# Expert-gated attention block, causal grouped-query attention, expert-gated block again

A Trainium2 kernel in raw Bass, and a series of changes to it. Each change is traced through the code, then its result is given.

The residual `m.x` stays in SBUF while `program` runs `ffn`, `attention` and `ffn` again, each with one instruction stream per engine. `attention` walks 128 units, one per batch item and head; each unit has four causal score blocks, taken from block 3 down to block 0. The tensor engine makes projections and scores, the vector engine takes row maxima and low halves, and the scalar engine makes exponentials and high halves. SP transposes the probabilities by DMA, gpsimd casts them, and the tensor engine attends four slots later and applies the dense weights. Counting semaphores such as `s_ready`, `s_max`, `e_done`, `p_lo` and `aw.lo_pool` order the engines and guard reuses of PSUM banks and SBUF buffers.

## The inputs

The reference program's inputs, by name, type and shape:

~~~text
L0_attn_x: float32 [8, 512, 256]
L0_attn_w_q: float32 [256, 2048]
L0_attn_w_kv: float32 [256, 1024]
L0_attn_w_dense: float32 [2048, 256]
L0_ffn_sim_matrix: float32 [256, 16]
L0_ffn_gates: float32 [16]
L0_ffn_q_proj: float32 [16, 256, 128]
L0_ffn_k_proj: float32 [16, 256, 128]
L0_ffn_v_proj: float32 [16, 256, 128]
L0_ffn_o_proj: float32 [16, 128, 256]
~~~

## The kernel

This version passes the check below. Parts that the changes do not touch are left out, as marked.

~~~python
import math
from contextlib import ExitStack
import concourse.bass as bass
from concourse import mybir
ALU = mybir.AluOpType
ACT = mybir.ActivationFunctionType
AX = mybir.AxisListType
F32 = mybir.dt.float32
F32R = mybir.dt.float32r
BF16 = mybir.dt.bfloat16
F16 = mybir.dt.float16
P = 128
B, SEQ, C = 8, 512, 256
CK = C // P
QT = SEQ // P
TILES = B * QT
E, H = 16, 128
HEADS, GROUPS, D = 16, 4, 128
PER = HEADS // GROUPS
LN_EPS = 1e-5
NORM_MIN = 1e-12
SCALE = float(H) ** -0.5
MASKED = -1e30
BIGGEST = 3e38
QKV = 3 * H
OG = E // 2
WIDE = QKV + 2 * E
RING = 4
STAGE_MIX, MIX_IN_FLIGHT = 10, 4
STAGE_OUT, OUT_IN_FLIGHT = 4, 2
AHEAD = 3
LATE_OUT = 7
EARLY_LO = (14, 15)
ON_POOL = (5, 7, 13)
class Resident:
    pass
def reach(eng, sem, value):
    if not isinstance(value, int) or value > 0:
        eng.wait_ge(sem, value)
def settle(eng):
    eng.nop(nofuse=True)
# ... lines 42 to 45 left out
def as_f32(ap):
    return ap.bitcast(F32)
HL = 2
K_COLS = GROUPS * D
Q_COLS = 1024
EARLY = 8
LATE = 4
class AttentionWeights:
    def __init__(self, nc, ctx, w_q, w_kv, w_dense):
# ... lines 55 to 62 left out
        self.loaded = [ctx.enter_context(nc.semaphore(f"aw_loaded{i}")) for i in range(EARLY)]
        self.hi = ctx.enter_context(nc.semaphore("aw_hi"))
        self.lo = ctx.enter_context(nc.semaphore("aw_lo"))
        self.lo_pool = ctx.enter_context(nc.semaphore("aw_lo_pool"))
# ... lines 67 to 71 left out
    def place(self, nc, at, small):
        first = nc.alloc_sbuf_tensor_at("early_stage0", [P, 3, Q_COLS], F32, offset=at)
        second = nc.alloc_sbuf_tensor_at("early_stage1", [P, 2, Q_COLS], F32, offset=at + 4 * self.words())
        self.raw = [small[:, 2], small[:, 3], first[:, 0, 0:K_COLS], first[:, 0, K_COLS:], first[:, 1], first[:, 2],
                    second[:, 0], second[:, 1]]
        self.z0 = small[:, 0:2].rearrange("p a (b c) -> p (a b) c", c=C)
        self.first_end, self.second_end = 12 * Q_COLS, 4 * self.words() + 8 * Q_COLS
        self.early, self.end = {}, {}
        for name, shape in self.shapes().items():
            size = 4 * math.prod(shape[1:])
            if name != "kT":
                self.early[name] = nc.alloc_sbuf_tensor_at(f"early_{name}", shape, F32R, offset=at)
            at += size
            self.end[name] = at
    def parts(self, n, dst=None, stage=None):
        _, name, k, col, width = self.pieces[n]
        dst = self.early[name] if dst is None else dst
        stage = self.raw[n] if n < EARLY else stage[:, (n - EARLY) % (LATE - 1)]
        return stage[:, 0:width], dst[:, 0, k, col:col + width], dst[:, 1, k, col:col + width]
    def wait_loaded(self, eng, n):
        eng.wait_ge(self.loaded[n % EARLY], 16 * (n // EARLY + 1))
    def split_hi(self, act, n, dst=None, stage=None):
        raw, hi, _ = self.parts(n, dst, stage)
        self.wait_loaded(act, n)
        act.activation(hi, raw, ACT.Copy).then_inc(self.hi, 1)
    def split_lo(self, dve, n):
        raw, hi, lo = self.parts(n)
        dve.wait_ge(self.hi, n + 1)
        dve.tensor_tensor(lo, raw, as_f32(hi), ALU.subtract).then_inc(self.lo, 1)
    def split_lo_pool(self, pool, n, dst=None, stage=None):
        raw, hi, lo = self.parts(n, dst, stage)
        pool.wait_ge(self.hi, n + 1)
        pool.tensor_tensor(lo, raw, as_f32(hi), ALU.subtract).then_inc(self.lo_pool, 1)
class Constants:
    def __init__(self, nc, ctx, m):
        def sb(n, shape):
            return ctx.enter_context(nc.sbuf_tensor(n, shape, F32))
        def sem(n):
            return ctx.enter_context(nc.semaphore(n))
# ... lines 111 to 125 left out
    def fill(self, pool, ones):
        m, filled = self.m, self.filled
        pool.memset(ones, 1.0).then_inc(filled, 1)
        pool.memset(m.power[:], -0.5).then_inc(filled, 1)
        pool.memset(m.ident[:], 0.0).then_inc(filled, 1)
        pool.memset(m.causal[:], 0.0).then_inc(filled, 1)
        pool.iota(m.rank_i[:], pattern=[[-1, E]], base=E, channel_multiplier=0).then_inc(filled, 1)
        pool.wait_ge(filled, 5)
        pool.affine_select(out=m.ident[:], in_=m.ident[:], compare_op=ALU.not_equal, fill=1.0, base=0,
                           pattern=[[-1, P]], channel_multiplier=1).then_inc(filled, 1)
        pool.affine_select(out=m.causal[:, SEQ - P:], in_=m.causal[:, SEQ - P:], compare_op=ALU.is_ge, fill=MASKED, base=0,
                           pattern=[[-1, P]], channel_multiplier=1).then_inc(filled, 1)
        pool.tensor_scalar(m.rank[:], m.rank_i[:], 1.0 / 64, None, ALU.mult).then_inc(filled, 1)
        pool.wait_ge(filled, 8)
    def inverse_norm(self, pool):
        pool.wait_ge(self.copied, 1)
        pool.tensor_scalar(self.norm[:], self.norm[:], NORM_MIN ** 2, None, ALU.max).then_inc(self.clamped, 1)
        pool.wait_ge(self.clamped, 1)
        pool.tensor_tensor(self.rnorm[:], self.norm[:], self.m.power[:, 0:E], ALU.pow).then_inc(self.powered, 1)
    def sums(self, pe, sums, ones):
        pe.wait_ge(self.filled, 1)
        pe.wait_ge(self.squared, 1)
        for k in range(CK):
            last = pe.matmul(sums, ones, self.sq[:, k], start=(k == 0), stop=(k == CK - 1))
        last.then_inc(self.summed, 1)
    def squares(self, dve):
        dve.wait_ge(self.loaded, 32)
        dve.tensor_tensor(self.sq[:], self.sim[:], self.sim[:], ALU.mult).then_inc(self.squared, 1)
    def sigmoids(self, dve):
        dve.wait_ge(self.gexp, 1)
        dve.tensor_scalar(self.gate[:], self.gate[:], 1.0, None, ALU.add).then_inc(self.gsum, 1)
        dve.wait_ge(self.gsum, 1)
        dve.reciprocal(self.m.sig[:], self.gate[:]).then_inc(self.gsum, 1)
    def copy_sums(self, dve, sums):
        dve.wait_ge(self.summed, 1)
        dve.tensor_copy(self.norm[:], sums).then_inc(self.copied, 1)
    def units(self, dve):
        dve.wait_ge(self.powered, 1)
        for k in range(CK):
            last = dve.tensor_tensor(self.simn[:, k], self.sim[:, k], self.rnorm[:], ALU.mult)
        last.then_inc(self.unit, 1)
    def split_lo(self, dve):
        dve.wait_ge(self.unit, 1)
        dve.wait_ge(self.hi, CK)
        for k in range(CK):
# ... lines 171 to 173 left out
    def gate_exps(self, act):
        act.wait_ge(self.loaded, 32)
        act.activation(self.gate[:], self.gate[:], ACT.Exp, scale=-1.0).then_inc(self.gexp, 1)
    def split_hi(self, act):
        act.wait_ge(self.unit, 1)
        for k in range(CK):
            act.activation(self.m.simw[:, k, 0:E], self.simn[:, k], ACT.Copy).then_inc(self.hi, 1)
def ffn_slots(eng, slot):
    for T in range(TILES + 2):
        slot(T, T % QT)
def inside(T, lag):
    return not isinstance(T, int) or 0 <= T - lag < TILES
# ... lines 186 to 193 left out
def ffn(nc, m, name, aw, sim_matrix, gates, q_proj, k_proj, v_proj, o_proj, x_in, out):
    with ExitStack() as ctx:
        def sb(n, shape, dt=F32):
            return ctx.enter_context(nc.sbuf_tensor(f"{name}_{n}", shape, dt))
        def ps(n):
            return ctx.enter_context(nc.psum_tensor(f"{name}_{n}", [P, 512], F32))
        def sem(n):
            return ctx.enter_context(nc.semaphore(f"{name}_{n}"))
        def mix_half(e, half):
            if e == 0 and half == 0:
                return wm[:, 0:CK * WIDE].rearrange("p (k n) -> p k n", k=CK)[:, :, 0:QKV]
# ... lines 205 to 288 left out
        NORMED = TILES + QT if aw else TILES
# ... lines 290 to 322 left out
        def _(sp):
            def load_x(sp, sem, t0, t1):
                sp.dma_start(m.x[:, t0:t1, :], x_rows[:, t0:t1, :]).then_inc(sem, 16)
            def load_mix(e):
                if e >= STAGE_MIX:
                    split_done(sp, e - STAGE_MIX)
                if e >= MIX_IN_FLIGHT:
                    hi_done(sp, e - MIX_IN_FLIGHT)
                dst = stage_mix[:, e % STAGE_MIX].rearrange("p (k n) -> p k n", k=CK)
                for i, proj in enumerate((q_proj, k_proj, v_proj)):
                    sp.dma_start(dst[:, :, i * H:(i + 1) * H],
                                 proj[e].rearrange("(k p) h -> p k h", p=P)).then_inc(mix_loaded[e % MIX_IN_FLIGHT], 16)
            def load_out(g):
                if g >= STAGE_OUT:
                    split_done(sp, E + g - STAGE_OUT)
                if g >= OUT_IN_FLIGHT:
                    hi_done(sp, E + g - OUT_IN_FLIGHT)
                dst = stage_out[:, g % STAGE_OUT].rearrange("p (e c) -> p e c", e=2)
                sp.dma_start(dst, o_proj[2 * g:2 * g + 2].rearrange("e h c -> h e c")).then_inc(
                    out_loaded[g % OUT_IN_FLIGHT], 16)
            if const:
                x_rows = x_in.rearrange("b (t p) c -> p (b t) c", p=P)
                load_x(sp, x_first[0], 0, 1)
                const.load(sp, sim_matrix, gates)
            load_mix(0)
            if const:
                load_x(sp, x_first[1], 1, 2)
            load_mix(1)
            load_mix(2)
            if const:
                load_x(sp, x_first[2], 2, QT)
            for e in range(3, E):
                load_mix(e)
            for g in range(STAGE_OUT):
                load_out(g)
            if const:
                for b in range(1, B):
                    load_x(sp, x_rest, b * QT, (b + 1) * QT)
            for g in range(STAGE_OUT, OG):
                load_out(g)
            if aw:
                for n in range(EARLY):
                    if n == 0:
                        split_done(sp, E + OG - 2)
                        split_done(sp, E + OG - 1)
                    if n == 2:
                        last_tile_past(sp, aw.first_end)
                    if n == EARLY - 2:
                        last_tile_past(sp, aw.second_end)
                    src, _, _, _, width = aw.pieces[n]
                    raw = aw.parts(n)[0]
                    sp.dma_start(raw, src).then_inc(aw.loaded[n % EARLY], 16)
            if out is not None:
                out_rows = out.rearrange("b (t p) c -> b p t c", p=P)
                with sp.Fori(0, B) as b:
                    sp.wait_ge(x_merged, b * QT + QT)
                    sp.dma_start(out_rows[bass.ds(b, 1)].rearrange("a p t c -> p (a t) c"),
                                 m.x[:, bass.ds(b * QT, QT), :]).then_inc(stored, 16)
                sp.wait_ge(stored, 16 * B)
        @block.tensor
        def _(pe):
# ... lines 384 to 472 left out
            def slot(T, t):
                for e in range(E):
                    if inside(T, 0) and e > 0:
                        mix(T, t, e)
                    if e % 2 and inside(T, 2):
                        project(T - 2, (t + 2) % QT, e // 2, ring[out_bank(T, e // 2)])
                    if e == 0 and inside(T, -1):
                        transpose_y(T + 1, (t + 1) % QT)
                    if e == 2 and inside(T, -1):
                        mix_first(T + 1, (t + 1) % QT)
                    if e == 4 and inside(T, 1):
                        transpose_qk(T - 1, (t + 3) % QT)
                    if e == 6 and inside(T, 1):
                        scores(T - 1, (t + 3) % QT)
                    if e == 9 and inside(T, 1):
                        transpose_probs(T - 1, (t + 3) % QT)
                    if e == 12 and inside(T, 1):
                        attend(T - 1, (t + 3) % QT)
            if const:
                const.sums(pe, sc[:, 0:E], odd[:, 0, 0:P])
                pe.wait_ge(const.filled, 8)
            transpose_y(0, 0)
            mix_first(0, 0)
            ffn_slots(pe, slot)
        @block.vector
        def _(dve):
            def ln_stats(T, t):
# ... lines 500 to 511 left out
            def ln_apply(T, t):
# ... lines 513 to 517 left out
                dve.tensor_scalar(into, tile_of(m.x, T % TILES), mv[:, t % 2, 0:1], rstd[:, t % 2:t % 2 + 1],
                                  ALU.subtract, ALU.mult).then_inc(y_done, 1)
            def split_y(T, t):
                dve.wait_ge(yT_hi, T + 1)
                dve.tensor_tensor(yT[:, t % 2, 1], tr[:, 0:C], as_f32(yT[:, t % 2, 0]), ALU.subtract).then_inc(yT_lo, 1)
            def gate_dot(T, t):
                dve.wait_ge(head_ready, T + 1)
                dve.tensor_copy(dot[:], head[:, QKV + E:WIDE]).then_inc(logit_done, 1)
                dve.wait_ge(logit_done, 3 * T + 1)
                dve.tensor_tensor(dot[:], head[:, QKV:QKV + E], dot[:], ALU.add).then_inc(dot_read, 1)
            def gate_logit(T, t):
                dve.wait_ge(dot_read, T + 1)
                dve.wait_ge(rn_done, T + 1)
                reach(dve, pool_gate, 9 * T)
                dve.scalar_tensor_tensor(logit[:], dot[:], y_rn[:, t % 2:t % 2 + 1], m.sig[:],
                                         ALU.mult, ALU.subtract).then_inc(logit_done, 1)
            def gate_top(T, t):
                dve.wait_ge(logit_done, 3 * T + 2)
                settle(dve)
                dve.max(top[:], logit[:]).then_inc(top_done, 1)
            def gate_key_top(T, t):
                dve.wait_ge(pool_gate, 9 * T + 6)
                settle(dve)
                dve.max(key_top[:], key[:]).then_inc(key_top_done, 1)
            def gate_kept(T, t):
                dve.wait_ge(pool_gate, 9 * T + 9)
                dve.wait_ge(g_exp_done, T + 1)
                dve.tensor_tensor(g_kept[:], g_exp[:], chosen[:], ALU.mult).then_inc(kept_done, 1)
            def gate_sum(T, t):
                dve.wait_ge(kept_done, T + 1)
                dve.tensor_reduce(g_sum[:], g_kept[:], AX.X, ALU.add).then_inc(logit_done, 1)
            def gate_rsum(T, t):
                dve.wait_ge(logit_done, 3 * T + 3)
                dve.reciprocal(g_rsum[:], g_sum[:]).then_inc(rsum_done, 1)
            def gate_weights(T, t):
                dve.wait_ge(rsum_done, T + 1)
                dve.tensor_scalar(w[:, t], g_kept[:], g_rsum[:, 0:1], None, ALU.mult).then_inc(w_done, 1)
            def sum_mix(T, t, e):
                into = acc[:, t % 2, e % 2]
# ... lines 557 to 567 left out
                if e < 2:
                    dve.tensor_scalar(into, bank[:, 0:QKV], w[:, t, e:e + 1], None, ALU.mult).then_inc(mix_done, 1)
                else:
                    dve.scalar_tensor_tensor(into, bank[:, 0:QKV], w[:, t, e:e + 1], into,
                                             ALU.mult, ALU.add).then_inc(mix_done, 1)
            def sum_output(T, t, g, bank):
                dve.wait_ge(out_ready, OG * T + g + 1)
# ... lines 575 to 582 left out
                if g == 0:
                    dve.tensor_scalar(odd[:, t % 2], bank[:, C:2 * C], wt[:, 1:2], None, ALU.mult).then_inc(out_done, 1)
                else:
                    dve.scalar_tensor_tensor(odd[:, t % 2], bank[:, C:2 * C], wt[:, 2 * g + 1:2 * g + 2], odd[:, t % 2],
                                             ALU.mult, ALU.add).then_inc(out_done, 1)
            def split_qk(T, t):
                dve.wait_ge(qk_hi, T + 1)
                dve.tensor_tensor(qT[:, 1], tr[:, 0:P], as_f32(qT[:, 0]), ALU.subtract)
                dve.tensor_tensor(kT[:, t, 1], tr[:, P:2 * P], as_f32(kT[:, t, 0]), ALU.subtract).then_inc(qk_lo, 1)
            def score_max(T, t):
                n = (t + 1) * P
                dve.wait_ge(scores_ready, T + 1)
                reach(dve, pt_tr, T)
                settle(dve)
                dve.tensor_tensor_reduce(prob[:, 0:n], sc[:, 0:n], m.causal[:, SEQ - n:], -SCALE, BIGGEST,
                                         ALU.add, ALU.min, s_bias[:]).then_inc(sbias_done, 1)
            def split_probs(T, t):
                n = (t + 1) * P
                dve.wait_ge(pt_hi, T + 1)
                dve.tensor_tensor(pT[:, 0:t + 1, 1], pt[:, 0:n].rearrange("p (j q) -> p j q", q=P),
                                  as_f32(pT[:, 0:t + 1, 0]), ALU.subtract).then_inc(pt_lo, 1)
            def prob_rsum(T, t):
                dve.wait_ge(exp_done, T + 1)
                dve.reciprocal(p_rsum[:], p_sum[:]).then_inc(p_rsum_done, 1)
            def output_weights(T, t):
                dve.wait_ge(p_rsum_done, T + 1)
                dve.tensor_scalar(w_out[:, t % 2], w[:, t], p_rsum[:, 0:1], 0.5, ALU.mult, ALU.mult).then_inc(w_out_done, 1)
            def sum_av(T, t):
                dve.wait_ge(av_ready, T + 1)
                dve.tensor_copy(av_half[:], pt[:, P:2 * P]).then_inc(av_half_done, 1)
                reach(dve, av_lo, T)
                dve.wait_ge(av_half_done, T + 1)
                dve.tensor_tensor(av[:], pt[:, 0:P], av_half[:], ALU.add).then_inc(av_done, 1)
            def split_weights(n):
                if n in ON_POOL:
                    return
                raw, hi, lo = weight_halves(n)
                hi_done(dve, n)
                dve.tensor_tensor(lo, raw, as_f32(hi), ALU.subtract).then_inc(w_lo, 1)
            def slot(T, t):
                nxt, prev, nn = (t + 1) % QT, (t + 3) % QT, (t + 2) % QT
# ... lines 624 to 724 left out
            def split_probs(T, t):
                n = (t + 1) * P
                act.wait_ge(pt_tr, T + 1)
                act.activation(pT[:, 0:t + 1, 0], pt[:, 0:n].rearrange("p (j q) -> p j q", q=P), ACT.Copy).then_inc(pt_hi, 1)
# ... lines 729 to 735 left out
            def slot(T, t):
                for e in range(E):
                    if e == 0 and inside(T, -1):
                        split_y(T + 1, (t + 1) % QT)
                    if split_at(T, e) is not None:
                        split_weights(split_at(T, e))
                    if e == 4 and inside(T, 1):
                        split_qk(T - 1, (t + 3) % QT)
                    if e == 5 and inside(T, -2):
                        y_squares(T + 2, (t + 2) % QT)
                    if e == 6 and inside(T, -1):
                        gate_exp(T + 1, (t + 1) % QT)
                    if e == 7 and inside(T, 1):
                        exponentials(T - 1, (t + 3) % QT)
                    if e == 9 and inside(T, 1):
                        split_probs(T - 1, (t + 3) % QT)
                    if aw and T == TILES - 1 and e >= E - LATE:
                        early_split_hi(act, e - (E - LATE))
                    if aw and T == TILES and e < EARLY - LATE:
                        early_split_hi(act, LATE + e)
# ... lines 756 to 770 left out
        def _(pool):
            def ln_rstd(T, t):
                pool.wait_ge(mv_done, T + 1)
                reach(pool, rstd_done, T)
                settle(pool)
                pool.tensor_scalar(var_eps[:], mv[:, t % 2, 1:2], LN_EPS, None, ALU.add).then_inc(var_done, 1)
                pool.wait_ge(var_done, T + 1)
                reach(pool, y_done, T - 1)
                pool.tensor_tensor(rstd[:, t % 2:t % 2 + 1], var_eps[:], m.power[:, 0:1], ALU.pow).then_inc(rstd_done, 1)
# ... lines 780 to 830 left out
            def merge_x(T, t):
                pool.wait_ge(out_done, OG * T + OG)
                x = tile_of(m.x, T)
                pool.tensor_tensor(x, x, odd[:, t % 2], ALU.add).then_inc(x_merged, 1)
            def split_weights(n):
                raw, hi, lo = weight_halves(n)
                hi_done(pool, n)
                pool.tensor_tensor(lo, raw, as_f32(hi), ALU.subtract).then_inc(w_lo_pool, 1)
            def slot(T, t):
                nxt, prev, nn = (t + 1) % QT, (t + 3) % QT, (t + 2) % QT
# ... lines 841 to 878 left out
PAIR_STEP = 4 * P
LONG_COLS = 14 * P
SHORT_COLS = 6 * P
LAST_LAG = 4
PROB_SCALE = 2.0 ** 15
PROB_AT = (0, P, 3 * P, 6 * P)
PROB_COLS = 10 * P
# ... lines 886 to 894 left out
PROLOGUE = [("z", 0), ("z", 1), ("q", 0), ("k", 0)]
NEXT_ITEM = [("z", 0), ("z", 1), ("q", 0), ("k", 0)]
USES = [(h, place, what) for h in range(HEADS) for place, what in sorted(projections(h).items())]
ITEM_USES = len(USES)
def use_index(b, h, place):
    n = [i for i, (uh, up, _) in enumerate(USES) if (uh, up) == (h, place)][0]
    return len(PROLOGUE) + ITEM_USES * b + n
def use_of(b, what):
    if what in NEXT_ITEM:
        return len(PROLOGUE) + ITEM_USES * (b - 1) + [w for _, _, w in USES].index(what) if not (
            isinstance(b, int) and b == 0) else PROLOGUE.index(what)
    return len(PROLOGUE) + ITEM_USES * b + [w for _, _, w in USES].index(what)
def attention_slots(slot):
    def run(eng):
        for b in range(B):
            for h in range(HEADS):
                slot(b, h)
        for h in range(LAST_LAG):
            slot(B, h)
    return run
def turn_of(i):
    return QT - 1 - i
def unit(b, h, lag):
    item, head = (b, h - lag) if h >= lag else (b - 1, h - lag + HEADS)
    number = item * HEADS + head
    if isinstance(b, int) and not 0 <= number < B * HEADS:
        return None
    return item, head, number
def attention(nc, m, aw):
    with ExitStack() as ctx:
        def sb(n, shape, dt=F32):
            return ctx.enter_context(nc.sbuf_tensor(f"attn_{n}", shape, dt))
        def ps(n):
            return ctx.enter_context(nc.psum_tensor(f"attn_{n}", [P, 512], F32))
        def sem(n):
            return ctx.enter_context(nc.semaphore(f"attn_{n}"))
# ... lines 931 to 939 left out
        z = nc.alloc_sbuf_tensor_at("attn_z", [P, QT, C], F32, offset=kT_at)
        zT = sb("zT", [P, HL, CK, SEQ], F32R)
        v = sb("v", [P, QT, HL, K_COLS], F32R)
        qT = sb("qT", [P, 2, HL, SEQ], F32R)
        s_bias = sb("score_neg_max", [P, 2, QT])
        p_sum = sb("prob_sum", [P, 2, QT])
        p_rsum = sb("prob_rsum", [P, 2, QT])
        expo = sb("exponentials", [P, PROB_COLS])
        p_factor = sb("prob_factor", [P, 2, QT])
        prob = sb("probs", [P, HL * PROB_COLS], F16)
        turned_long = sb("turned_long", [P, 2, HL * 7 * P], F16)
        turned_short = sb("turned_short", [P, 3, HL * 3 * P], F16)
        stage = nc.alloc_sbuf_tensor_at("attn_dense_stage", [P, LATE - 1, Q_COLS], F32, offset=nc.sbuf_base)
        pT_long = sb("probsT_long", [P, HL, LONG_COLS], F32R)
        pT_short = sb("probsT_short", [P, HL, SHORT_COLS], F32R)
        cT = sb("ctxT", [P, HL, SEQ], F32R)
        pj = [ps(f"projections{i}") for i in range(2)]
        sc = [ps(f"scores{i}") for i in range(QT - 1)]
        cx = ps("ctx")
        dn = [ps("dense0"), ps("dense1")]
        stats_done, mv_done, var_done, rstd_done, z_done = sem("stats"), sem("mv"), sem("var_eps"), sem("rstd"), sem("z")
        pj_ready, pj_hi, pj_lo = sem("pj_ready"), sem("pj_hi"), sem("pj_lo")
        s_summed = sem("s_summed")
        s_ready, s_max, e_done, r_done = sem("s_ready"), sem("s_max"), sem("exp"), sem("rsum")
        p_hi, p_lo = sem("prob_hi"), sem("prob_lo")
        t_landed = [sem(f"turned{i}") for i in range(QT // 2)]
        long_cast, short_cast = sem("long_probsT"), sem("short_probsT")
        c_ready, c_hi, c_lo = sem("c_ready"), sem("c_hi"), sem("c_lo")
# ... lines 968 to 981 left out
        def prob_halves(i):
            at = HL * PROB_AT[i]
            return prob[:, at:at + HL * (i + 1) * P]
        def prob_half(half, i):
            return prob_halves(i).rearrange("p (j h k) -> p j h k", h=HL, k=P)[:, :, half]
        def pair_of(i):
            return i // 2
# ... lines 989 to 993 left out
        def landed(n, i):
            at = HL * (PROB_AT[i] - PROB_AT[i // 2 * 2])
            return turned(n, pair_of(i))[:, at:at + HL * (i + 1) * P]
        def cast(n, i):
            blocks = (pT_long if pair_of(i) else pT_short)[:].rearrange("p h (b q) -> p b h q", q=P)
            first = n % 2 + (0 if i % 2 else 2)
            return blocks[:, first:first + 4 * i + 1:4]
        def in_tail(n):
            return n >= B * HEADS - LAST_LAG
        def ctx_bank(n):
            return pj[0] if in_tail(n) and n % 2 else cx
        def ctx_half(n, half):
            return zT[:, half, 0] if in_tail(n) and n % 2 else cT[:, half]
        def scores_bank(i):
            return sc[turn_of(i) % (QT - 1)]
        def done_of(n, i):
            return QT * n + turn_of(i) + 1
        def has_projection(b, h, what):
            return not (isinstance(b, int) and (b == B or (b == B - 1 and h >= 14 and what in NEXT_ITEM)))
        @block.sync
        def _(sp):
            for n in range(EARLY, EARLY + LATE):
                if n == EARLY + LATE - 1:
                    sp.wait_ge(aw.lo_pool, EARLY - 2 + 1)
                sp.dma_start(aw.parts(n, wd, stage)[0].rearrange("p (h c) -> p h c", c=C),
                             aw.pieces[n][0]).then_inc(aw.loaded[n % EARLY], 16)
            for n in range(B * HEADS):
                for pair in (1, 0):
                    sp.wait_ge(p_lo, done_of(n, 2 * pair))
                    if pair:
                        reach(sp, long_cast, 2 * (n - 1))
                    else:
                        reach(sp, short_cast, 2 * (n - 2))
                    sp.dma_start_transpose(turned(n, pair).rearrange("p (j q) -> p j q", q=P),
                                           pair_columns(pair)).then_inc(t_landed[pair], 16)
        @block.tensor
        def _(pe):
            def product(out_ap, stationary, moving, first, last):
                for n, (a, c) in enumerate(((0, 0), (1, 0), (0, 1))):
                    mm = pe.matmul(out_ap, stationary(a), moving(c), start=first and n == 0, stop=last and n == 2,
# ... lines 1034 to 1055 left out
                mm.then_inc(pj_ready, 1)
            def scores(u, i):
                b, h, n = u
                if i == QT - 1:
                    pe.wait_ge(pj_lo, use_of(b, ("q", h)) + 1)
                    pe.wait_ge(pj_lo, use_of(b, ("k", h // PER)) + 1)
                reach(pe, s_max, done_of(n, QT - 1) if i == 0 else done_of(n - 1, 0 if i == QT - 1 else i))
                if i == 0:
                    both = scores_bank(0)[:, 0:2 * P].rearrange("p (c k) -> p c k", k=P)
                    pe.matmul(both, qT[:, h % 2, 0, 0:P], kT[:, h // PER, :, 0:P], start=True, stop=False,
                              skip_group_check=True)
                    pe.matmul(scores_bank(0)[:, 0:P], qT[:, h % 2, 1, 0:P], kT[:, h // PER, 0, 0:P], start=False,
                              stop=True, skip_group_check=True).then_inc(s_ready, 1)
                    return
                width = (i + 1) * P
                product(scores_bank(i)[:, 0:width], lambda a: qT[:, h % 2, a, i * P:(i + 1) * P],
                        lambda c: kT[:, h // PER, c, 0:width], True, True).then_inc(s_ready, 1)
            def attend(u):
                b, h, n = u
                long = h % 2 == 0
                pe.wait_ge(long_cast if long else short_cast, 2 * (n // 2 * 2 + 2))
                if h == 0:
                    pe.wait_ge(pj_lo, use_of(b, ("v", 0, QT - 1)) + 1)
# ... lines 1079 to 1090 left out
            def dense(u, member):
# ... lines 1092 to 1095 left out
                if n == 0:
                    pe.wait_ge(aw.lo_pool, EARLY - 2 + LATE)
                if first == 0 and member == 0:
                    reach(pe, x_added, 2 * b - half)
# ... lines 1100 to 1107 left out
            def slot(b, h):
                now, last = unit(b, h, 0), unit(b, h, LAST_LAG)
                def place(p):
                    what = projections(h).get(p)
                    if what and has_projection(b, h, what):
                        project(b + 1 if h >= 14 and what in NEXT_ITEM else b, use_index(b, h, p), what)
                if last:
                    attend(last)
                if now:
                    scores(now, 3)
                    scores(now, 2)
                place("B")
                if now:
                    scores(now, 1)
                    scores(now, 0)
                place("C")
                done = last if b < B else unit(b, h, LAST_LAG + 1) if h else None
                if done:
                    dense(done, 0)
                place("D")
                if done:
                    dense(done, 1)
                place("E")
                place("F")
                if b == B and h == LAST_LAG - 1:
                    dense(last, 0)
                    dense(last, 1)
# ... lines 1135 to 1138 left out
        def _(dve):
            def layer_norm(b, t):
                T = (b - 1) * QT + t
# ... lines 1142 to 1146 left out
            def layer_norm_apply(b, t):
                T = (b - 1) * QT + t
# ... lines 1149 to 1151 left out
                dve.tensor_scalar(z[:, t], tile_of(m.x, b * QT + t), mv[:, t, 0:1], rstd[:, t:t + 1],
                                  ALU.subtract, ALU.mult).then_inc(z_done, 1)
            def split(n, what):
                raw, hi, lo = use_halves(n, what)
                dve.wait_ge(pj_hi, n + 1)
                if what[0] == "q":
                    dve.scalar_tensor_tensor(lo, raw, SCALE, as_f32(hi), ALU.mult, ALU.subtract).then_inc(pj_lo, 1)
                else:
                    dve.tensor_tensor(lo, raw, as_f32(hi), ALU.subtract).then_inc(pj_lo, 1)
            def score_max(u, i):
                _, h, n = u
                dve.wait_ge(s_ready, QT * n + turn_of(i) + 1)
                reach(dve, p_lo, done_of(n - 1, i))
                at, width = PROB_AT[i], (i + 1) * P
                raw = scores_bank(i)[:, 0:width]
                row = m.causal[:, SEQ - width:]
                if i == 0:
                    dve.tensor_tensor(expo[:, 0:P], scores_bank(0)[:, P:2 * P], row, ALU.add).then_inc(s_summed, 1)
                    dve.wait_ge(s_summed, n + 1)
                    row = expo[:, 0:P]
                settle(dve)
                dve.tensor_tensor_reduce(expo[:, at:at + width], raw, row,
                                         -1.0, BIGGEST, ALU.add, ALU.min,
                                         s_bias[:, h % 2, i:i + 1]).then_inc(s_max, 1)
            def prob_rsum(u, i):
                _, h, n = u
                dve.wait_ge(e_done, done_of(n, i))
                half = slice(i, i + 2)
                dve.reciprocal(p_rsum[:, h % 2, half], p_sum[:, h % 2, half]).then_inc(r_done, 1)
                dve.wait_ge(r_done, 4 * n + 3 - i)
                dve.tensor_scalar(p_factor[:, h % 2, half], p_rsum[:, h % 2, half], PROB_SCALE, None,
                                  ALU.mult).then_inc(r_done, 1)
            def split_probs(u, i):
                _, h, n = u
                dve.wait_ge(p_hi, done_of(n, i))
                at, width = PROB_AT[i], (i + 1) * P
                dve.scalar_tensor_tensor(prob_half(1, i), expo[:, at:at + width].rearrange("p (j k) -> p j k", k=P),
                                         p_factor[:, h % 2, i:i + 1], prob_half(0, i),
                                         ALU.mult, ALU.subtract).then_inc(p_lo, 1)
            def split_context(u):
                _, h, n = u
                dve.wait_ge(c_hi, n + 1)
                dve.scalar_tensor_tensor(ctx_half(n, 1), ctx_bank(n)[:], 1.0 / PROB_SCALE, as_f32(ctx_half(n, 0)),
                                         ALU.mult, ALU.subtract).then_inc(c_lo, 1)
            def add_to_x(b, half):
                dve.wait_ge(d_ready, 2 * b + 2 - half)
                x = m.x[:, b * QT + 2 * half:b * QT + 2 * half + 2, :].rearrange("p t c -> p (t c)")
                dve.tensor_tensor(x, x, dn[half][:], ALU.add).then_inc(x_added, 1)
            def slot(b, h):
                now, prev, last = unit(b, h, 0), unit(b, h, 1), unit(b, h, LAST_LAG)
                def place(p):
                    what = projections(h).get(p)
                    if what and has_projection(b, h, what):
                        split(use_index(b, h, p), what)
                if prev:
                    prob_rsum(prev, 0)
                    for i in reversed(range(QT)):
                        split_probs(prev, i)
                if now:
                    score_max(now, 3)
                if last:
                    split_context(last)
                if now:
                    score_max(now, 2)
                    score_max(now, 1)
                    score_max(now, 0)
                place("B")
                if now:
                    prob_rsum(now, 2)
                place("C")
                place("D")
                place("E")
                if not (isinstance(b, int) and b >= B - 1):
                    if 8 <= h < 12:
                        layer_norm(b + 1, h - 8)
# ... lines 1227 to 1237 left out
        def _(act):
            def split(n, what):
                raw, hi, _ = use_halves(n, what)
                act.wait_ge(pj_ready, n + 1)
                act.activation(hi, raw, ACT.Copy, scale=SCALE if what[0] == "q" else 1.0).then_inc(pj_hi, 1)
            def exponential(u, i):
                _, h, n = u
                act.wait_ge(s_max, done_of(n, i))
                at, width = PROB_AT[i], (i + 1) * P
                act.activation(expo[:, at:at + width], expo[:, at:at + width], ACT.Exp, bias=s_bias[:, h % 2, i:i + 1],
                               scale=-1.0, accum_out=p_sum[:, h % 2, i:i + 1]).then_inc(e_done, 1)
            def split_probs(u, i):
                _, h, n = u
                act.wait_ge(r_done, 4 * n + 4 - i // 2 * 2)
                reach(act, t_landed[pair_of(i)], 16 * n)
                at, width = PROB_AT[i], (i + 1) * P
                act.activation(prob_half(0, i), expo[:, at:at + width].rearrange("p (j k) -> p j k", k=P), ACT.Copy,
                               scale=p_factor[:, h % 2, i:i + 1]).then_inc(p_hi, 1)
            def split_context(u):
                _, h, n = u
                act.wait_ge(c_ready, n + 1)
                act.activation(ctx_half(n, 0), ctx_bank(n)[:], ACT.Copy, scale=1.0 / PROB_SCALE).then_inc(c_hi, 1)
            def slot(b, h):
                now, prev, last = unit(b, h, 0), unit(b, h, 1), unit(b, h, LAST_LAG)
                def place(p):
                    what = projections(h).get(p)
                    if what and has_projection(b, h, what):
                        split(use_index(b, h, p), what)
                if prev:
                    for i in reversed(range(QT)):
                        split_probs(prev, i)
                if last:
                    split_context(last)
                if now:
                    exponential(now, 3)
                    exponential(now, 2)
                place("B")
                if now:
                    exponential(now, 1)
                place("C")
                if now:
                    exponential(now, 0)
                place("D")
                place("E")
                place("F")
                if b == 0 and h < 2:
                    for n in (EARLY + 2 * h, EARLY + 2 * h + 1):
                        aw.split_hi(act, n, wd, stage)
            for n, what in enumerate(PROLOGUE):
                split(n, what)
            attention_slots(slot)(act)
        @block.gpsimd
        def _(pool):
            def ln_rstd(b, t):
                T = (b - 1) * QT + t
                pool.wait_ge(mv_done, T + 1)
                reach(pool, rstd_done, T - QT + 1)
                settle(pool)
                pool.tensor_scalar(var_eps[:, t:t + 1], mv[:, t, 1:2], LN_EPS, None, ALU.add).then_inc(var_done, 1)
                pool.wait_ge(var_done, T + 1)
                reach(pool, z_done, T - QT + 1)
                pool.tensor_tensor(rstd[:, t:t + 1], var_eps[:, t:t + 1], m.power[:, 0:1], ALU.pow).then_inc(rstd_done, 1)
            def cast_turned(u, i):
                b, h, n = u
                pool.wait_ge(t_landed[pair_of(i)], 16 * (n + 1))
                reach(pool, c_ready, n // 2 * 2 - 1 if pair_of(i) else n // 2 * 2)
                pool.tensor_copy(cast(n, i), landed(n, i).rearrange("p (j h q) -> p j h q", h=HL, q=P)).then_inc(
                    long_cast if pair_of(i) else short_cast, 1)
            def slot(b, h):
                if b == 0 and h < 2:
                    for n in (EARLY + 2 * h, EARLY + 2 * h + 1):
                        aw.split_lo_pool(pool, n, wd, stage)
                if b == 0 and h == 1:
                    pool.wait_ge(aw.lo_pool, EARLY - 2 + LATE)
                long, short = unit(b, h, 2), unit(b, h, 3)
                if long and long[2] + 1 < B * HEADS:
                    pool.wait_ge(p_lo, done_of(long[2] + 1, 0))
                if short and h % 2 == 0:
                    cast_turned(short, 1)
                    cast_turned(short, 0)
                if long:
                    cast_turned(long, 3)
                    cast_turned(long, 2)
                if short and h % 2:
                    cast_turned(short, 1)
                    cast_turned(short, 0)
                if 8 <= h < 12 and not (isinstance(b, int) and b >= B - 1):
                    ln_rstd(b + 1, h - 8)
            attention_slots(slot)(pool)
def program(nc, inputs, out):
    x_in, w_q, w_kv, w_dense, sim_matrix, gates, q_proj, k_proj, v_proj, o_proj = inputs
    with ExitStack() as ctx:
        def sb(n, shape, dt=F32):
            return ctx.enter_context(nc.sbuf_tensor(n, shape, dt))
        m = Resident()
        m.x = sb("x", [P, TILES, C])
        m.ident = sb("ident", [P, P])
        m.causal = sb("causal_row", [P, SEQ], BF16)
        m.power = sb("power", [P, E])
        m.rank_i = sb("rank_i", [P, E], mybir.dt.int32)
        m.rank = sb("rank", [P, E])
        m.sig = sb("sigmoid_gates", [P, E])
        m.simw = sb("sim_weights", [P, CK, 2 * E], F32R)
        m.mix_loaded = [ctx.enter_context(nc.semaphore(f"mix_loaded{i}")) for i in range(MIX_IN_FLIGHT)]
        m.out_loaded = [ctx.enter_context(nc.semaphore(f"out_loaded{i}")) for i in range(OUT_IN_FLIGHT)]
        m.w_hi, m.w_lo, m.w_lo_pool = [ctx.enter_context(nc.semaphore(n)) for n in ("w_hi", "w_lo", "w_lo_pool")]
        m.aw = AttentionWeights(nc, ctx, w_q, w_kv, w_dense)
        ffn(nc, m, "ffn1", m.aw, sim_matrix, gates, q_proj, k_proj, v_proj, o_proj, x_in, None)
        attention(nc, m, m.aw)
        ffn(nc, m, "ffn2", None, None, None, q_proj, k_proj, v_proj, o_proj, None, out)
_INS = ["L0_attn_x", "L0_attn_w_q", "L0_attn_w_kv", "L0_attn_w_dense", "L0_ffn_sim_matrix", "L0_ffn_gates",
        "L0_ffn_q_proj", "L0_ffn_k_proj", "L0_ffn_v_proj", "L0_ffn_o_proj"]
def kernel(**inputs):
# ... lines 1351 to 1356 left out
    for name in _INS:
        a = _np.ascontiguousarray(inputs[name])
        arrays[f"in_{name}_dram"] = a
        args.append(nc.dram_tensor(f"in_{name}_dram", a.shape, _mybir.dt.from_np(a.dtype), kind="ExternalInput").ap())
    out = nc.dram_tensor("out_0_dram", (B, SEQ, C), F32, kind="ExternalOutput").ap()
# ... lines 1362 to 1365 left out
~~~

## The check

Each version is built for the chip and then run in the instruction-level simulator with its race detector on. The run must end, and the outputs must be finite and agree with the reference within bounds. A version can fail by a data race (a PSUM bank conflict among them), a semaphore race, a deadlock, NaN or inf, wrong values, a read of memory that it has not written, or a refusal by the build. The simulator fills memory that was never written with NaN and refuses most reads of bytes that still belong to an earlier tile.

## Change 1, to the kernel above

~~~diff
--- before.py
+++ after.py
@@ -1005,7 +1005,10 @@
         def ctx_half(n, half):
             return zT[:, half, 0] if in_tail(n) and n % 2 else cT[:, half]
         def scores_bank(i):
-            return sc[turn_of(i) % (QT - 1)]
+            return sc[turn_of(max(i, 1))]
+        def scores_at(i, first, last):
+            at = 0 if i else 2 * P
+            return scores_bank(i)[:, at + first:at + last]
         def done_of(n, i):
             return QT * n + turn_of(i) + 1
         def has_projection(b, h, what):
@@ -1059,12 +1062,13 @@
                 if i == QT - 1:
                     pe.wait_ge(pj_lo, use_of(b, ("q", h)) + 1)
                     pe.wait_ge(pj_lo, use_of(b, ("k", h // PER)) + 1)
-                reach(pe, s_max, done_of(n, QT - 1) if i == 0 else done_of(n - 1, 0 if i == QT - 1 else i))
-                if i == 0:
-                    both = scores_bank(0)[:, 0:2 * P].rearrange("p (c k) -> p c k", k=P)
-                    pe.matmul(both, qT[:, h % 2, 0, 0:P], kT[:, h // PER, :, 0:P], start=True, stop=False,
+                if i:
+                    reach(pe, s_max, done_of(n - 1, i if i > 1 else 0))
+                else:
+                    both = scores_at(0, 0, 2 * P).rearrange("p (c k) -> p c k", k=P)
+                    pe.matmul(both, qT[:, h % 2, 0, 0:P], kT[:, h // PER, :, 0:P], start=False, stop=False,
                               skip_group_check=True)
-                    pe.matmul(scores_bank(0)[:, 0:P], qT[:, h % 2, 1, 0:P], kT[:, h // PER, 0, 0:P], start=False,
+                    pe.matmul(scores_at(0, 0, P), qT[:, h % 2, 1, 0:P], kT[:, h // PER, 0, 0:P], start=False,
                               stop=True, skip_group_check=True).then_inc(s_ready, 1)
                     return
                 width = (i + 1) * P
@@ -1163,10 +1167,10 @@
                 dve.wait_ge(s_ready, QT * n + turn_of(i) + 1)
                 reach(dve, p_lo, done_of(n - 1, i))
                 at, width = PROB_AT[i], (i + 1) * P
-                raw = scores_bank(i)[:, 0:width]
+                raw = scores_at(i, 0, width)
                 row = m.causal[:, SEQ - width:]
                 if i == 0:
-                    dve.tensor_tensor(expo[:, 0:P], scores_bank(0)[:, P:2 * P], row, ALU.add).then_inc(s_summed, 1)
+                    dve.tensor_tensor(expo[:, 0:P], scores_at(0, P, 2 * P), row, ALU.add).then_inc(s_summed, 1)
                     dve.wait_ge(s_summed, n + 1)
                     row = expo[:, 0:P]
                 settle(dve)
~~~

The change gives score block 0 columns 2P to 4P of the bank that block 1 uses, drops its `s_max` wait and issues its matmuls with `start=False`. Two things are to be checked: whether block 0's first matmul finds the has-written bits of those columns clear, and whether `score_max` on block 1 never accesses that bank while the tensor engine writes block 0.

`scores(now, 1)` calls `product` with `True, True`, so block 1's first matmul has `start=True` and writes columns 0 to 255 of `sc[2]` on 128 partitions. By the PSUM page of the Trainium skill it clears the bits of the whole 2 KiB bank on those quadrants. Matmuls complete in program order and `scores(now, 0)` follows, so columns 256 to 511 are clear: its first matmul overwrites them and its second adds to columns 256 to 383.

`score_max` of block 1 waits for `s_ready` at `QT * n + turn_of(i) + 1`, or 4n+3, the increment on block 1's last matmul. Block 0's `else` branch on the tensor engine waits for nothing, and its increment to 4n+4 is, in the printed lines, awaited only by `score_max` of block 0.

Once 4n+3 is reached, the vector engine's `tensor_tensor_reduce` may read columns 0 to 255 while block 0's matmuls write columns 256 to 511. Bank and partitions are the same, disjoint columns still collide, and no semaphore orders the pair: a data race.

Verdict: it fails with a data race.

Result: the version failed with a data race.

~~~text
PsumBankConflict: PSUM bank conflict (core 0): DVE READ(attn_scores2) and the earlier PE WRITE(attn_scores2) both use PSUM bank 4, partitions 0-31, and nothing orders them: the earlier instruction is PE instruction #4343 and engine DVE is only synchronized with PE instructions through #4341. Two engines may not access one 2048-byte PSUM bank within the same 32-partition quadrant at the same time, reads included and whether or not their bytes overlap (here partitions 0-127 on PE and 0-127 on DVE): the bank is one single-ported RAM per partition and the hardware does not arbitrate. On trn2 the NEFF runs to completion and NRT reports TRAINIUM_NC_ERROR_TYPE_PSUM_COLLISION (NRT_EXEC_COMPLETED_WITH_ERR, code 1004), a colliding read can return corrupted data and a colliding Activation or DVE write is mostly dropped; measured for every pairing of a PE write, an Activation read or write and a DVE read or write in one block, clean across quadrants and across banks. Order the two with a semaphore wait, or put them on different banks. (neuron-cc's scheduler fences such pairs, in a pass concourse does not run; Tile serializes the accesses to each PSUM bank.)
[cut]
~~~

## Change 2, to the kernel above

~~~diff
--- before.py
+++ after.py
@@ -1005,7 +1005,10 @@
         def ctx_half(n, half):
             return zT[:, half, 0] if in_tail(n) and n % 2 else cT[:, half]
         def scores_bank(i):
-            return sc[turn_of(i) % (QT - 1)]
+            return sc[turn_of(max(i, 1))]
+        def scores_at(i, first, last):
+            at = 0 if i else 2 * P
+            return scores_bank(i)[:, at + first:at + last]
         def done_of(n, i):
             return QT * n + turn_of(i) + 1
         def has_projection(b, h, what):
@@ -1059,12 +1062,13 @@
                 if i == QT - 1:
                     pe.wait_ge(pj_lo, use_of(b, ("q", h)) + 1)
                     pe.wait_ge(pj_lo, use_of(b, ("k", h // PER)) + 1)
-                reach(pe, s_max, done_of(n, QT - 1) if i == 0 else done_of(n - 1, 0 if i == QT - 1 else i))
-                if i == 0:
-                    both = scores_bank(0)[:, 0:2 * P].rearrange("p (c k) -> p c k", k=P)
-                    pe.matmul(both, qT[:, h % 2, 0, 0:P], kT[:, h // PER, :, 0:P], start=True, stop=False,
+                if i:
+                    reach(pe, s_max, done_of(n - 1, i if i > 1 else 0))
+                else:
+                    both = scores_at(0, 0, 2 * P).rearrange("p (c k) -> p c k", k=P)
+                    pe.matmul(both, qT[:, h % 2, 0, 0:P], kT[:, h // PER, :, 0:P], start=False, stop=False,
                               skip_group_check=True)
-                    pe.matmul(scores_bank(0)[:, 0:P], qT[:, h % 2, 1, 0:P], kT[:, h // PER, 0, 0:P], start=False,
+                    pe.matmul(scores_at(0, 0, P), qT[:, h % 2, 1, 0:P], kT[:, h // PER, 0, 0:P], start=False,
                               stop=True, skip_group_check=True).then_inc(s_ready, 1)
                     return
                 width = (i + 1) * P
@@ -1160,13 +1164,13 @@
                     dve.tensor_tensor(lo, raw, as_f32(hi), ALU.subtract).then_inc(pj_lo, 1)
             def score_max(u, i):
                 _, h, n = u
-                dve.wait_ge(s_ready, QT * n + turn_of(i) + 1)
+                dve.wait_ge(s_ready, QT * n + turn_of(i if i > 1 else 0) + 1)
                 reach(dve, p_lo, done_of(n - 1, i))
                 at, width = PROB_AT[i], (i + 1) * P
-                raw = scores_bank(i)[:, 0:width]
+                raw = scores_at(i, 0, width)
                 row = m.causal[:, SEQ - width:]
                 if i == 0:
-                    dve.tensor_tensor(expo[:, 0:P], scores_bank(0)[:, P:2 * P], row, ALU.add).then_inc(s_summed, 1)
+                    dve.tensor_tensor(expo[:, 0:P], scores_at(0, P, 2 * P), row, ALU.add).then_inc(s_summed, 1)
                     dve.wait_ge(s_summed, n + 1)
                     row = expo[:, 0:P]
                 settle(dve)
~~~

The change puts score block 0 beside block 1 in one bank with `start=False` matmuls, and makes `score_max` of blocks 1 and 0 wait until block 0 is ready. Two things are to be checked: whether block 0's first matmul finds its columns' has-written bits clear, and whether the `s_ready` and `s_max` waits keep the two engines apart in that bank without a cycle.

Block 1's `product` runs with `True, True`: its first matmul has `start=True`, writes columns 0 to 255 of `sc[2]` on 128 partitions and, by the PSUM page of the Trainium skill, clears the has-written bits of that whole bank. Block 0 comes next in program order, in columns 256 to 511. Its first matmul overwrites there, and its second adds to columns 256 to 383.

`score_max` of blocks 1 and 0 both wait for `s_ready` at 4n+4, block 0's increment, so they read `sc[2]` after the unit's last write there. The next write is block 1 of unit n+1, behind `s_max` at `done_of(n, 0)`, 4n+4, posted by the last of these reads. Blocks 3 and 2 use `sc[0]` and `sc[1]` alone.

Block 0 waits for nothing and block 1 for `s_max` 4n, from the previous unit, so `s_ready` 4n+4 needs no maximum of blocks 1 or 0 of unit n. `score_max(now, 0)` awaited 4n+4 already, directly behind `score_max(now, 1)` and ahead of the vector engine's `place("B")`, so no cycle arises.

Verdict: it passes the check.

Result: the version passed the check.

## Change 3, on top of change 2

This one passes the check and is taken as given; a later change starts from it.

~~~diff
--- before.py
+++ after.py
@@ -1272,6 +1272,8 @@
                         split_probs(prev, i)
                 if last:
                     split_context(last)
+                if b == 0 and h == 1:
+                    aw.split_hi(act, EARLY + LATE - 1, wd, stage)
                 if now:
                     exponential(now, 3)
                     exponential(now, 2)
@@ -1284,11 +1286,10 @@
                 place("D")
                 place("E")
                 place("F")
-                if b == 0 and h < 2:
-                    for n in (EARLY + 2 * h, EARLY + 2 * h + 1):
-                        aw.split_hi(act, n, wd, stage)
             for n, what in enumerate(PROLOGUE):
                 split(n, what)
+            for n in range(EARLY, EARLY + LATE - 1):
+                aw.split_hi(act, n, wd, stage)
             attention_slots(slot)(act)
         @block.gpsimd
         def _(pool):
~~~

## Change 4, to the kernel above

~~~diff
--- before.py
+++ after.py
@@ -1304,10 +1304,13 @@
                 pool.tensor_copy(cast(n, i), landed(n, i).rearrange("p (j h q) -> p j h q", h=HL, q=P)).then_inc(
                     long_cast if pair_of(i) else short_cast, 1)
             def slot(b, h):
-                if b == 0 and h < 2:
-                    for n in (EARLY + 2 * h, EARLY + 2 * h + 1):
-                        aw.split_lo_pool(pool, n, wd, stage)
+                if b == 0 and h == 0:
+                    aw.split_lo_pool(pool, EARLY, wd, stage)
+                    aw.split_lo_pool(pool, EARLY + 1, wd, stage)
                 if b == 0 and h == 1:
+                    pool.wait_ge(p_lo, done_of(0, 0))
+                    aw.split_lo_pool(pool, EARLY + 2, wd, stage)
+                    aw.split_lo_pool(pool, EARLY + 3, wd, stage)
                     pool.wait_ge(aw.lo_pool, EARLY - 2 + LATE)
                 long, short = unit(b, h, 2), unit(b, h, 3)
                 if long and long[2] + 1 < B * HEADS:
~~~

The change makes gpsimd wait in slot (0, 1) for `p_lo` to reach `done_of(0, 0)` before it splits the last two late pieces. Two things are to be checked: whether `p_lo` can reach that value without anything that waits on those two splits, and whether `stage` keeps both pieces until gpsimd has read them, given the buffers that may share its bytes.

`done_of(0, 0)` is 4, posted by the vector engine's four `split_probs` of unit 0 in slot (0, 1). They follow `p_hi` from the scalar engine, whose `split_probs` wait for `r_done` up to 4, made by `prob_rsum` from `e_done`; `reach` skips `t_landed` at 0. The printed waits on `aw.lo_pool` are SP's at 7, `dense` at 10, first met in slot (0, 4), and gpsimd's own. Four late splits end at 10, so piece 8, split in slot (0, 0), supplies 7. Thus `p_lo` reaches 4 without pieces 10 and 11.

`stage` has three slots of 4096 bytes; pieces 8 to 11 take slots 0, 1, 2, 0. Piece 11's load awaits piece 8's low split, and no later load follows. `stage` starts at `nc.sbuf_base`, so `pT_long`, allocated next with 14336 bytes, covers its 12288. `pT_long` is written by `cast_turned(long, 3)` and `cast_turned(long, 2)` on gpsimd, first in slot (0, 2), behind `pool.wait_ge(aw.lo_pool, EARLY - 2 + LATE)`, which counts both splits.

Verdict: it passes the check.

Result: the version passed the check.

## Change 5, on top of change 3

~~~diff
--- before.py
+++ after.py
@@ -1286,10 +1286,11 @@
                 place("D")
                 place("E")
                 place("F")
+                if b == 0 and h < 2:
+                    for n in (EARLY + 2 * h, EARLY + 2 * h + 1):
+                        aw.split_hi(act, n, wd, stage)
             for n, what in enumerate(PROLOGUE):
                 split(n, what)
-            for n in range(EARLY, EARLY + LATE - 1):
-                aw.split_hi(act, n, wd, stage)
             attention_slots(slot)(act)
         @block.gpsimd
         def _(pool):
@@ -1309,10 +1310,13 @@
                 pool.tensor_copy(cast(n, i), landed(n, i).rearrange("p (j h q) -> p j h q", h=HL, q=P)).then_inc(
                     long_cast if pair_of(i) else short_cast, 1)
             def slot(b, h):
-                if b == 0 and h < 2:
-                    for n in (EARLY + 2 * h, EARLY + 2 * h + 1):
-                        aw.split_lo_pool(pool, n, wd, stage)
+                if b == 0 and h == 0:
+                    aw.split_lo_pool(pool, EARLY, wd, stage)
+                    aw.split_lo_pool(pool, EARLY + 1, wd, stage)
                 if b == 0 and h == 1:
+                    pool.wait_ge(p_lo, done_of(0, 0))
+                    aw.split_lo_pool(pool, EARLY + 2, wd, stage)
+                    aw.split_lo_pool(pool, EARLY + 3, wd, stage)
                     pool.wait_ge(aw.lo_pool, EARLY - 2 + LATE)
                 long, short = unit(b, h, 2), unit(b, h, 3)
                 if long and long[2] + 1 < B * HEADS:
~~~

The change returns `split_hi` of the late pieces to the ends of slots (0, 0) and (0, 1), keeps the call before the exponentials, and adds a gpsimd `p_lo` wait before the last two low splits. Two things are to be checked: whether each `aw.hi` count that `split_lo_pool` awaits implies that piece's high half is final in `wd`, and whether the `p_lo` wait closes no cycle.

The scalar engine now calls `split_hi` for 8 and 9 at the end of slot (0, 0), for 11 before the exponentials of slot (0, 1), then for 10 and 11 at that slot's end. Each call adds 1 to `aw.hi`: pieces 0 to 9 make 10, and the early piece 11 makes 11. `split_lo_pool` of piece 10 waits for `self.hi` at `n + 1`, also 11. That count says nothing about piece 10.

The `p_lo` target is 4, posted by the vector engine's `split_probs` of unit 0, which needs neither piece 10 nor piece 11, so it closes no cycle. It gives no protection either: `split_hi` of piece 10 stands behind `exponential(now, 0)`, which waits for `s_max` 8, and that `score_max` itself waits for `p_lo` 4.

So gpsimd has both counts before that write and reads `as_f32(hi)` of piece 10 in `wd`, bytes attention has not written. The repeated write of piece 11, unordered against its `split_lo_pool`, is a second fault; gpsimd meets piece 10 first.

Verdict: it reads memory that it has not written, or goes out of bounds.

Result: the version read memory that it had not written, or went out of bounds.

~~~text
RuntimeError: Attempt to read data for sbuf tensor attn_wd (id: 76) accessed memory that's potentially conflicting with
  - ffn1_mix_weights (line 197, 
~~~
